# A change to a kernel

A Trainium2 kernel in raw Bass. Each change is traced through the code before it is run; then its result is given, and at the end why.

## The inputs

From the reference program:

~~~python
kernel_name = 'mk_decoder_postln_d2_seqx_r4_c6d460'
~~~

The reference program's inputs, by name, type and shape:

~~~text
x: float32 [4, 512, 512]
ctx_1024: float32 [4, 512, 256]
L0_attn_q_w: float32 [512, 512]
L0_attn_q_b: float32 [512]
L0_attn_k_w: float32 [512, 512]
L0_attn_k_b: float32 [512]
L0_attn_v_w: float32 [512, 512]
L0_attn_v_b: float32 [512]
L0_attn_o_w: float32 [512, 512]
L0_attn_o_b: float32 [512]
L0_xattn_in_proj_w: float32 [512, 256]
L0_xattn_conv_w: float32 [512, 1, 4]
L0_xattn_conv_b: float32 [512]
L0_xattn_x_proj_w: float32 [48, 512]
L0_xattn_dt_proj_w: float32 [512, 16]
L0_xattn_dt_proj_b: float32 [512]
L0_xattn_A_log: float32 [512, 16]
L0_xattn_D: float32 [512]
L0_ffn_w_fc: float32 [1280, 512]
L0_ffn_w_proj: float32 [512, 1280]
L1_attn_weight_qkv: float32 [768, 512]
L1_attn_weight_proj: float32 [512, 512]
L1_xattn_Wq: float32 [512, 2048]
L1_xattn_Wk: float32 [256, 2048]
L1_xattn_Wv: float32 [256, 2048]
L1_xattn_Wo: float32 [2048, 512]
L1_xattn_gq: float32 [128]
L1_xattn_gk: float32 [128]
L1_ffn_lut: float32 [16]
L1_ffn_gate_idx: int32 [1376, 512]
L1_ffn_up_idx: int32 [1376, 512]
L1_ffn_down_idx: int32 [512, 1376]
~~~

## The kernel

This version passes the check below. Parts that the changes do not touch are left out, as marked.

~~~python
from contextlib import ExitStack
import numpy as np
import concourse.bass as bass
from concourse import mybir
F32 = mybir.dt.float32
F32R = mybir.dt.float32r
I32 = mybir.dt.int32
U32 = mybir.dt.uint32
ALU = mybir.AluOpType
ACT = mybir.ActivationFunctionType
AX = mybir.AxisListType
P = 128
B, S, D = 4, 512, 512
KD = D // P
NT = S // P
# ... lines 16 to 23 left out
KVH, QPK = 4, 4
# ... lines 25 to 40 left out
START = 1
STORED0 = 16
def after(c, per, k):
    return c * per + k
# ... lines 45 to 48 left out
        self.nc, self.at = nc, at
    def __call__(self, name, shape, dt=F32):
        t = self.nc.alloc_sbuf_tensor_at(name, shape, dt, offset=self.at)
        size = 4
        for n in shape[1:]:
            size *= n
        self.at += (size + 31) // 32 * 32
        return t
def build(nc, io, stages=5):
    x_in, out = io["x"], io["out"]
    bc_dram = nc.dram_tensor("bc_dram", [B, 2, NST, S], F32).ap()
    w_dram = nc.dram_tensor("w_dram", [NIDX], F32).ap()
    wq_dram = nc.dram_tensor("wq_dram", [XH, P, 2 * KD * P], F32).ap()
    wkv_dram = nc.dram_tensor("wkv_dram", [XH // 4, 2, P, 2 * KC * 4 * XD], F32).ap()
    kept = [nc.dram_tensor(f"x{n}_dram", [B, S, D], F32).ap() for n in range(1, 6)]
    with ExitStack() as ctx:
        sems = []
        def sem(name):
            sems.append(ctx.enter_context(nc.semaphore(name)))
            return sems[-1]
        bank = [ctx.enter_context(nc.psum_tensor(f"bank{i}", [P, 512], F32)) for i in range(8)]
        sb = Space(nc, 16512)
        ident = sb("ident", [P, P])
        ones = sb("ones", [P, P])
        blockmask = sb("blockmask", [P, P])
        hmask = sb("hmask", [P, 4, H0])
        hexp = sb("hexp", [H0, D])
        xc = sb("xc", [P, 2, NT, D])
        xT_at = sb.at
        xT = sb("xT", [P, KD, S])
        xo = sb("xo", [P, NT, D])
# ... lines 80 to 86 stand in the diff
        passed = sem("passed")
        ones_set = sem("ones_set")
        x_loaded = [sem("x_loaded0"), sem("x_loaded1")]
        ln_sum = sem("ln_sum")
        ln_stats = sem("ln_stats")
# ... lines 92 to 97 stand in the diff
        a_done = sem("a_done")
        v_full = sem("v_full")
        stage_loaded = [sem(f"stage_loaded{n}") for n in range(5)]
        down_loaded = [sem(f"down_loaded{n}") for n in range(4)]
        TILES4 = {}
        def list4(*names):
            for name in names:
                TILES4[name] = len(TILES4)
        list4(*[("k", 0, t) for t in range(NT)], *[("v", 0, t) for t in range(NT)], *[("x", k) for k in range(KD)],
              ("q", 0), ("kT", 0))
        for hh in range(XH):
            if hh + 1 < XH:
                list4(("q", hh + 1))
            if hh:
                list4(("o", hh - 1))
            if hh % 4 == 1 and hh // 4 < 3:
                list4(*[("v", hh // 4 + 1, t) for t in range(NT)])
            if hh + 1 < XH:
                list4(("kT", hh + 1))
            list4(*[("pT", hh, k) for k in range(NT)])
            if hh % 4 == 2 and hh // 4 < 3:
                list4(*[("k", hh // 4 + 1, t) for t in range(NT)])
        list4(("o", XH - 1))
        USES = {}
        def list0(*names):
            for name in names:
                USES[name] = len(USES)
        list0(*[("in", 0, n) for n in range(KI)], *[("x", 0, k) for k in range(KD)], ("xdbl", 0),
              *[("dt", 0, n) for n in range(KI)], ("v", 0, 0), ("v", 0, 1), ("v", 0, 2))
        for c in range(B):
            more = c + 1 < B
# ... lines 129 to 177 left out
            for b in range(1, B):
                list3(("at", c, b))
                if c + 1 < B:
                    list3(*[("qkv", c + 1, b - 1, n) for n in range(2)])
            if c + 1 < B:
                list3(*[("qkv", c + 1, B - 1, n) for n in range(2)])
        PER_A = [0, 4 + KF0, 16, len(TILES4), 4 + KF1]
        RING = [2, 4, 4, 3, 4]
        PER_V = [0, 4, 4, 4 * XH + 4, KF1 + 4]
        PER_T = [8, 4, 4, 4, 4]
        A0, V0, T0 = ([sum(per[:n]) * B for n in range(6)] for per in (PER_A, PER_V, PER_T))
        L0 = [16 * n for n in (16, 2, 2, 2, 2)]
        def x_count(n, i):
            return 16 * (n * B // 2 + i + 1)
        def hold(eng):
            eng.sem_inc(passed, 1)
        def ln_first(dve, T, k, free, psum, x, scalar=None):
            dve.wait_ge(ln_out, START + free)
            if scalar is None:
                dve.tensor_tensor(rsum[:, k, :], psum, x, ALU.add).then_inc(ln_sum, 1)
            else:
                dve.scalar_tensor_tensor(rsum[:, k, :], psum, scalar, x, ALU.mult, ALU.add)\
                    .then_inc(ln_sum, 1)
            dve.wait_ge(ln_sum, START + T + 1)
            dve.bn_stats(st6[:, k, 0:6], rsum[:, k, :]).then_inc(ln_stats, 1)
            dve.wait_ge(ln_stats, START + T + 1)
            hold(dve)
            dve.bn_aggr(mv[:, k, :], st6[:, k, 0:6]).then_inc(ln_moments, 1)
        def ln_pool(pool, T, k):
            pool.wait_ge(ln_moments, START + T + 1)
            hold(pool)
# ... lines 209 to 214 stand in the diff
                              ALU.subtract, ALU.mult).then_inc(ln_out, 1)
        s1 = Space(nc, shared_end)
        wq = s1("wq", [P, KD, D]); wk = s1("wk", [P, KD, D])
        wv = s1("wv", [P, KD, D]); wo = s1("wo", [P, KD, D])
        w_in = s1("w_in", [P, KC, DI])
        w_xp = s1("w_xp", [P, KI, DTR + 2 * NST])
        w_dt = s1("w_dt", [DTR, DI])
        qb = s1("qb", [P, KD]); qbn = s1("qbn", [P, KD])
        rows = s1("rows", [6, D], F32R); pick = s1("pick", [6, 3, P], F32R); parts = s1("parts", [6, 4])
        diagD = s1("diagD", [P, KI, P])
        cw = s1("cw", [P, KI, KW]); cb = s1("cb", [P, KI])
        dtb = s1("dtb", [P, KI]); Dc = s1("Dc", [P, KI])
        A = s1("A", [P, KI, NST])
        ctxT = s1("ctxT", [P, KC, S])
        u = s1("u", [P, KI, S]); dt = s1("dt", [P, 2, KI, S]); du = s1("du", [P, KI, S])
        Bb = s1("Bb", [P, 2, 2, S]); Cb = s1("Cb", [P, 2, 2, S])
        h = s1("h", [P, HR, 2, S]); yacc = s1("yacc", [P, KI, S])
        xdbl = s1("xdbl", [DTR + 2 * NST, S])
        qp = s1("qp", [P, KD, S])
        kp = s1("kp", [P, NT, D])
        va = s1("va", [P, NT, 4, P + 2])
        kvb = s1("kvb", [P, 4, P]); ksb = s1("ksb", [P, 4, H0])
        zr = s1("zr", [H0, S]); zT = s1("zT", [P, NT, H0])
        er = s1("er", [P, 2, 2, S])
        x1 = xo
        rows_in = zr
        e_t = yacc
        one_e = kp
        ctx_loaded = sem("ctx_loaded"); w_in_loaded = sem("w_in_loaded"); columns_loaded = sem("columns_loaded")
        dt_loaded = sem("dt_loaded"); wq_loaded = sem("wq_loaded"); wv_loaded = sem("wv_loaded"); wk_loaded = sem("wk_loaded")
        wo0_loaded = sem("wo0_loaded"); rows_loaded = sem("rows_loaded"); ident_loaded = sem("ident_loaded")
# ... lines 246 to 269 left out
        hr = s2("hr", [P, 2, S]); h2 = s2("h2", [P, 2, S])
        x_hi = s2("x_hi", [P, KD, S], F32R); x_lo = s2("x_lo", [P, KD, S], F32R)
        tneg = Space(nc, s2.at)("tneg", [P, KD * F0])
        s2h = Space(nc, shared_end)
        h_hi = s2h("h_hi", [P, KF0, S], F32R); h_lo = s2h("h_lo", [P, KF0, S], F32R)
# ... lines 275 to 285 left out
        at3T = s3("at3T", [P, KD, S])
# ... lines 287 to 297 left out
        oT = s4("oT", [P, XH, S]); woh = s4("woh", [P, 2, D])
# ... lines 299 to 302 left out
        w_hi3 = Space(nc, s4.at)("w_hi3", [P, 2, D], F32R); q4 = s4("q4", [P, 2, S])
        sq = s4("sq", [P, S])
        w_lo3 = Space(nc, s4.at)("w_lo3", [P, 2, D], F32R); kr = s4("kr", [P, 2, S])
        rq = s4("rq", [P, 2, 2, 4]); kss = s4("kss", [P, NT, 4])
        o_hi3 = Space(nc, s4.at)("o_hi3", [P, 2, S], F32R); o_lo3 = Space(nc, s4.at + 2 * 4 * S)("o_lo3", [P, 2, S], F32R)
        p4 = s4("p4", [P, NT, S]); pT = s4("pT", [P, NT, S])
# ... lines 309 to 312 left out
        ctx4 = s4("ctx4", [P, KC, S]); g2 = s4("g2", [P, 4]); lut = s4("lut_sb", [P, LUT])
        ctx_hi = s4("ctx_hi", [P, KC, S], F32R); ctx_lo = s4("ctx_lo", [P, KC, S], F32R)
        x_hi3 = Space(nc, xT_at)("x_hi3", [P, KD, S], F32R); x_lo3 = s4("x_lo3", [P, KD, S], F32R)
# ... lines 316 to 340 left out
        y_hi = Space(nc, xT_at)("y_hi", [P, KD, S], F32R); y_lo = s5("y_lo", [P, KD, S], F32R)
        w_rounded = sem("w_rounded"); gate_split = sem("gate_split"); up_split = sem("up_split"); y_split = sem("y_split")
        sg = s5("sg", [P, 2, S]); h5 = s5("h5", [P, 2, S])
        h5_hi = s5("h5_hi", [P, HR5, S], F32R); h5_lo = s5("h5_lo", [P, HR5, S], F32R)
# ... lines 345 to 363 left out
        def _(sp):
            def load_chunk(n, c, p, view):
                if n in (1, 4):
                    sp.wait_ge(stored, STORED0 + 16 * (n - 1) * B + 16 * (c + 1))
                sp.wait_ge(ln_sum, START + T0[n] + after(c, PER_T[n], -PER_T[n]))
                sp.dma_start(xc[:, p, :, :], view(kept[n - 1], c)).then_inc(x_loaded[p], 16)
            def weights(n, dst, src):
                sp.dma_start(dst[:], src.rearrange("(k p) n -> p k n", p=P)).then_inc(stage_loaded[n], 16)
# ... lines 372 to 374 left out
            def load_w(dst, name, loaded):
                sp.dma_start(dst[:], io[name].rearrange("(k p) n -> p k n", p=P)).then_inc(loaded, 16)
# ... lines 377 to 382 left out
            for dst, name in ((qb, "q_b"), (cb, "conv_b"), (dtb, "dt_b"), (Dc, "D")):
                sp.dma_start(dst[:], io[name]).then_inc(columns_loaded, 16)
# ... lines 385 to 393 left out
            for dst, name in ((blockmask, "c_block"), (hmask, "c_hmask")):
                sp.dma_start(dst[:], io[name]).then_inc(consts_in, 16)
            load_w(wq, "wq", wq_loaded)
            load_w(wo, "wo", wo0_loaded)
            for c in range(B):
# ... lines 399 to 406 left out
                hold(sp)
# ... lines 408 to 422 left out
            if stages >= 3:
                sp.wait_ge(stored, STORED0 + 32 * B)
                for c in range(B):
                    load_chunk(2, c, c % 2, places_of)
            if stages >= 4:
# ... lines 428 to 487 left out
                for c in range(B):
                    for p in (c % 2,):
                        sp.wait_ge(stored, STORED0 + 48 * B)
# ... lines 491 to 534 left out
            sp.wait_ge(stored, STORED0 + 16 * B * stages)
        @block.tensor
        def _(pe):
            def group(dst, pairs, inc=None):
                for k, (l, r) in enumerate(pairs):
                    m = pe.matmul(dst, l, r, start=(k == 0), stop=(k == len(pairs) - 1))
# ... lines 541 to 555 left out
            def use(*name):
                k = USES[name]
                for last, n in USES.items():
                    if n == k - 2:
                        pe.wait_ge(*FREED[last])
# ... lines 561 to 595 left out
            def keys_values(c, n, gs):
# ... lines 597 to 600 left out
                for a, g in enumerate(gs):
                    dst = d[:, a * (P + 2):(a + 1) * (P + 2)]
                    group(dst, [(kp[:, t, g * P:(g + 1) * P], va[:, t, g, :]) for t in range(NT)], bank_full if g in (2, 3) else None)
# ... lines 604 to 655 left out
            pe.wait_ge(stored, STORED0)
# ... lines 657 to 793 left out
            if stages >= 4:
# ... lines 795 to 801 left out
                for c in range(B):
                    for i, p in ((c // 2, c % 2),):
# ... lines 804 to 807 left out
                        def three4(dst, pairs, inc):
                            for n, (l, r) in enumerate(pairs):
                                m = pe.matmul(dst, l, r, start=(n == 0), stop=(n == len(pairs) - 1))
# ... lines 811 to 929 left out
            if stages >= 5:
                def three(c, dst, w_hi, w_lo, f0, fw, inc):
                    for k in range(KD):
                        pe.wait_ge(a_done, START + A0[4] + after(c, PER_A[4], k + 1))
                        pe.matmul(dst, w_hi[:, k, f0:f0 + fw], y_hi[:, k, :], start=(k == 0), stop=False)
                        pe.matmul(dst, w_lo[:, k, f0:f0 + fw], y_hi[:, k, :], start=False, stop=False)
                    for k in range(KD):
                        pe.wait_ge(y_split, START + after(c, KD, k + 1))
                        m = pe.matmul(dst, w_hi[:, k, f0:f0 + fw], y_lo[:, k, :], start=False, stop=(k == KD - 1))
# ... lines 939 to 976 left out
        def _(act):
# ... lines 978 to 980 left out
            def bring(dst, src, **more):
                act.activation(dst, src, ACT.Copy, **more).then_inc(a_done, 1)
# ... lines 983 to 992 left out
            def exp_relu(j, name, bias, minus):
                d, free = full(*name)
                act.wait_ge(qk_ready, START + max(0, j - 1))
                act.activation(er[:, j % 2, 0, :], d[:, :], ACT.Relu, scale=-1.0, bias=minus).then_inc(neg_ready, 1)
                act.activation(er[:, j % 2, 1, :], d[:, :], ACT.Relu, bias=bias).then_inc(free, 1)
                act.wait_ge(neg_ready, START + j + 1)
                act.activation(er[:, j % 2, 0, :], er[:, j % 2, 0, :], ACT.Exp, scale=-1.0).then_inc(e_ready, 1)
            def query(c, n):
                exp_relu(8 * c + 4 + n, ("q", c, n), qb[:, n:n + 1], qbn[:, n:n + 1])
            def key(c, t):
                exp_relu(8 * c + t, ("k", c, t), 0.0, 0.0)
            def value(c, t):
                d, free = full("v", c, t)
                act.activation(va[:, t, :, 0:P], d[:, :].rearrange("p (g e) -> p g e", g=4), ACT.Copy).then_inc(free, 1)
            def gate_u(c):
                for et in range(KI):
                    act.wait_ge(*FREED["in", c, et])
                    act.activation(u[:, et, :], u[:, et, :], ACT.Silu, bias=cb[:, et:et + 1]).then_inc(u_ready, 1)
            def copy_xdbl(c):
                d, free = full("xdbl", c)
                act.wait_ge(xdbl_stored, START + 16 * c)
                act.activation(xdbl[:, :], d[0:DTR + 2 * NST, :], ACT.Copy).then_inc(free, 1)
                act.wait_ge(*FREED["xdbl", c])
                act.sem_inc(xdbl_copied, 1)
                act.dma_start(bc_dram[bass.ds(c, 1), :, :, :].rearrange("a e n s -> (a e n) s"),
                              xdbl[DTR:DTR + 2 * NST, :]).then_inc(xdbl_stored, 16)
            def relu_abs(c, et):
                d, free = full("dt", c, et)
                act.activation(dt[:, c % 2, et, :], d[:, :], ACT.Relu, bias=dtb[:, et:et + 1])
                act.activation(e_t[:, et, :], d[:, :], ACT.Abs, bias=dtb[:, et:et + 1]).then_inc(free, 1)
            def exp_pair(c, m):
                act.wait_ge(*FREED["dt", c, 2 * m])
                act.wait_ge(*FREED["dt", c, 2 * m + 1])
                act.activation(e_t[:, 2 * m:2 * m + 2, :], e_t[:, 2 * m:2 * m + 2, :], ACT.Exp, scale=-1.0).then_inc(sp_e, 1)
            def plus_one(c, m):
                act.wait_ge(sp_e, START + after(c, 2, m + 1))
                act.activation(one_e[:, 2 * m:2 * m + 2, :], e_t[:, 2 * m:2 * m + 2, :], ACT.Identity, bias=1.0).then_inc(sp_p, 1)
# ... lines 1030 to 1035 stand in the diff
                    act.wait_ge(dt_ready, START + after(c + 1, 2, 2))
                for m in range(2):
                    act.activation(yacc[:, 2 * m:2 * m + 2, :], x1[:, 2 * m:2 * m + 2, :], ACT.Silu).then_inc(silu_ready, 1)
            for k in range(KD):
                turned(0, k)
            gate_u(0)
            act.wait_ge(rows_loaded, START + 48)
            act.activation(rows[:, :], rows_in[0:6, :], ACT.Copy).then_inc(rows_hi, 1)
            copy_xdbl(0)
            for et in range(KI):
                relu_abs(0, et)
            for m in range(2):
                exp_pair(0, m)
            for m in range(2):
                plus_one(0, m)
            logs(0)
            value(0, 0)
            value(0, 1)
            for c in range(B):
                more = c + 1 < B
                for U in range(NU):
                    w, et = unit_of(U)
                    if w == 0:
                        act.wait_ge(dt_ready, START + after(c, 2, et // 2 + 1))
                    for n in range(2):
                        G = 2 * (c * NU + U) + n
                        act.wait_ge(scanned, START + max(0, G - 1))
                        act.activation(bank[2 + n][:, :], dt[:, c % 2, et, :], ACT.Exp,
                                       scale=A[:, et, 2 * w + n:2 * w + n + 1]).then_inc(dA_ready, 1)
                        if n == 0:
                            if U == 0:
                                value(c, 2)
                            if U == 1:
                                value(c, 3)
                            if U == 16 and more:
                                turned(c + 1, 0)
                            if U == 18 and more:
                                turned(c + 1, 1)
                            if U == 20:
                                d, free = full("zt", c)
                                act.activation(zr[:, :], d[0:H0, :], ACT.Copy).then_inc(free, 1)
                                if more:
                                    turned(c + 1, 3)
                            if U in (20, 21) and more:
                                relu_abs(c + 1, 2 * U - 40)
                            if U in (22, 23):
                                act.wait_ge(qk_ready, START + after(c, 8, 8))
                                for g in (2 * U - 44, 2 * U - 43):
                                    d, free = full("spread", c, g)
                                    act.activation(er[:, g // 2, g % 2, :], d[:, :], ACT.Copy).then_inc(free, 1)
# ... lines 1086 to 1091 stand in the diff
                                key(c, U - 4)
                            if U == 8:
                                key(c, 3)
                            if U in (10, 12, 14):
                                query(c, (U - 10) // 2)
                            if U == 15:
                                query(c, 3)
                            if U == 13 and more:
                                gate_u(c + 1)
                            if U == 18 and more:
                                copy_xdbl(c + 1)
                                turned(c + 1, 2)
                            if U in (20, 21) and more:
                                relu_abs(c + 1, 2 * U - 39)
                            if U in (22, 23) and more:
                                exp_pair(c + 1, U - 22)
                            if U == 24 and more:
                                plus_one(c + 1, 1)
                            if U == 26 and more:
                                logs(c + 1)
                            if U == 31:
                                if more:
                                    value(c + 1, 0)
                                    value(c + 1, 1)
                                gate_x1(c)
            if stages >= 2:
                act.wait_ge(y_added, START + after(B, NU, 0))
                act.wait_ge(fc_loaded, START + 16)
                act.activation(wabs[:, :], w1[:, :, :].rearrange("p k n -> p (k n)"), ACT.Abs, accum_out=am[:, 0, 0:1])\
                    .then_inc(abs_sum, 1)
                act.wait_ge(abs_sum, START + 1)
# ... lines 1123 to 1131 left out
                for c in range(B):
                    for p in (c % 2,):
# ... lines 1134 to 1136 left out
                        for f in range(KF0):
                            d = filled(1, c, 4 + f)
                            act.wait_ge(h2_ready, START + after(c, KF0, max(0, f - 1)))
                            act.activation(hr[:, f % 2, :], d[:, :], ACT.Relu, scale=am[:, 1, 0:1]).then_inc(a_done, 1)
# ... lines 1141 to 1145 left out
            if stages >= 3:
                act.wait_ge(a_full, START + A0[2])
                for dst, name in ((wqkv, "wqkv"), (wpr, "wpr")):
                    act.dma_start(dst[:], io[name].rearrange("(k p) n -> p k n", p=P)).then_inc(stage_loaded[2], 16)
# ... lines 1150 to 1163 left out
                def exps(c, b):
                    s = sce[:, b * H0:(b + 1) * H0, 0:b + 1]
                    act.wait_ge(sm_sub, START + after(c, B, b + 1))
                    act.activation(s, s, ACT.Exp, scale=float(HD) ** -0.5).then_inc(sm_exp, 1)
# ... lines 1168 to 1197 left out
            if stages >= 4:
                act.wait_ge(stage_loaded[3], START + L0[3])
                for c in range(B):
                    for p in (c % 2,):
# ... lines 1202 to 1216 left out
                        def turned_keys(hh):
                            act.wait_ge(g2_ready, START + 1)
                            bring(kr[:, hh % 2, :], got("kT", hh), scale=g2[:, 2:3])
                        def exps(hh):
                            for t in range(NT):
                                act.wait_ge(nmax_ready, START + after(c, 4 * XH, 4 * hh + t + 1))
                                act.activation(p4[:, t, :], bank[4 + t][:, :], ACT.Exp, bias=sm4[:, 4 + t:5 + t],
                                               scale=rq[:, hh % 2, 1, t:t + 1], accum_out=sm4[:, 8 + t:9 + t]).then_inc(p_exp, 1)
# ... lines 1225 to 1336 left out
        def _(dve):
            def norms(n, c, psum_of, x_of, dst_of, k0, v0, scalar=None, between=()):
# ... lines 1339 to 1341 left out
                def last(t):
                    ln_last(dve, T0[n] + after(c, PER_T[n], k0 + t), t % 2, dst_of(t))
# ... lines 1344 to 1346 left out
                for t in range(1, NT):
                    first(t)
                    last(t - 1)
                last(NT - 1)
# ... lines 1351 to 1354 left out
            dve.tensor_scalar(A[:, :, :], A[:, :, :], -1.0, None, ALU.mult).then_inc(A_neg, 1)
            dve.tensor_scalar(qbn[:, :], qb[:, :], -1.0, None, ALU.mult).then_inc(A_neg, 1)
# ... lines 1357 to 1359 left out
            def conv(c, et):
                d, free = full("in", c, et)
                dve.wait_ge(du_ready, START + after(c, KI, 0))
                dve.tensor_scalar(u[:, et, :], d[:, :], cw[:, et, KW - 1:KW], None, ALU.mult).then_inc(conv_step, 1)
                for j in range(KW - 2, -1, -1):
                    late = KW - 1 - j
                    dve.wait_ge(conv_step, START + after(c, 3 * KI, 3 * et + late))
                    dve.scalar_tensor_tensor(u[:, et, late:], d[:, 0:S - late], cw[:, et, j:j + 1], u[:, et, late:],
                                             ALU.mult, ALU.add).then_inc(conv_step if j else free, 1)
            def elu(j, dst):
                dve.wait_ge(e_ready, START + j + 1)
                dve.tensor_tensor(dst, er[:, j % 2, 0, :], er[:, j % 2, 1, :], ALU.add).then_inc(qk_ready, 1)
# ... lines 1372 to 1388 left out
                    dve.tensor_tensor(dt[:, c % 2, two, :], dt[:, c % 2, two, :], e_t[:, two, :], ALU.add).then_inc(dt_ready, 1)
            def unit(c, U):
                w, et = unit_of(U)
                G, W = c * NU + U, c * NW + w
                s = G % HR
                dve.wait_ge(dBu_ready, START + G + 1)
                for n in range(2):
                    dve.wait_ge(dA_ready, START + 2 * G + n + 1)
                    dve.tensor_tensor_scan(h[:, s, n, :], bank[2 + n][:, :], h[:, s, n, :], 0.0,
                                           ALU.mult, ALU.add).then_inc(scanned, 1)
                if et == 0:
                    dve.wait_ge(c_loaded[w % 2], START + 16 * (W // 2 + 1))
                dve.wait_ge(scanned, START + 2 * G + 2)
                dve.tensor_tensor(h[:, s, :, :], h[:, s, :, :], Cb[:, w % 2, :, :], ALU.mult).then_inc(hC_ready, 1)
            def key_value(c, g):
                d, free = full("kv", c, g // 3)
                a = g % 3 * (P + 2)
                dve.tensor_tensor(kvb[:, g, :], d[:, a:a + P], blockmask[:, :], ALU.mult).then_inc(kv_masked, 1)
                m = dve.tensor_tensor(ksb[:, g, :], hmask[:, g, :], d[:, a + P:a + P + 1].to_broadcast([P, H0]), ALU.mult)
                if g >= 2:
                    m.then_inc(free, 1)
            def normalise(c):
                d, free = full("z", c)
                zf = zT[:, :, :].rearrange("p t n -> p (t n)")
                dve.tensor_scalar(zf, d[:, 0:NT * H0], 1e-6, None, ALU.add).then_inc(free, 1)
                dve.wait_ge(*FREED["z", c])
                dve.reciprocal(zf, zf).then_inc(z_ready, 1)
            def attended(c, g):
                d, free = full("at", c, g)
                dve.wait_ge(*FREED["spread", c, g])
                dve.tensor_tensor(er[:, g // 2, g % 2, :], d[:, :], er[:, g // 2, g % 2, :], ALU.mult).then_inc(free, 1)
# ... lines 1420 to 1428 stand in the diff
                    dve.wait_ge(silu_ready, START + after(c, 2, et // 2 + 1))
                    dve.tensor_tensor(yacc[:, et, :], bank[4 + et][:, :], yacc[:, et, :], ALU.mult).then_inc(y_gated, 1)
            def first_gated(c, t):
                d, _ = full("yt", c, t)
                ln_first(dve, after(c, 8, 4 + t), t % 2, after(c, 8, 4 + max(0, t - 1)), d[:, :], x1[:, t, :])
            def last_gated(c, t):
                ln_last(dve, after(c, 8, 4 + t), t % 2, xo[:, t, :])
            for et in range(KI):
                conv(0, et)
            dve.wait_ge(ident_loaded, START + 16)
            dve.tensor_reduce(parts[:, 0:1], ident[0:6, 1:6:2], AX.X, ALU.add).then_inc(parts_set, 1)
            dve.tensor_reduce(parts[:, 1:4], ident[0:6, 0:6].rearrange("p (j e) -> p j e", e=2), AX.X, ALU.add).then_inc(parts_set, 1)
            dve.wait_ge(parts_set, START + 2)
            dve.tensor_scalar(parts[:, 0:1], parts[:, 0:1], -1.0, None, ALU.mult).then_inc(parts_set, 1)
            for j in range(3):
                dve.tensor_scalar(pick[:, j, :], ones[0:6, :], parts[:, 1 + j:2 + j], None, ALU.mult)
            for et in range(KI):
                dve.tensor_scalar(diagD[:, et, :], ident[:, :], Dc[:, et:et + 1], None, ALU.mult).then_inc(D_ready, 1)
            dve.wait_ge(parts_set, START + 3)
            dve.wait_ge(rows_hi, START + 1)
            dve.scalar_tensor_tensor(rows[:, :], rows[:, :], parts[:, 0:1], rows_in[0:6, :], ALU.mult, ALU.add).then_inc(rows_ready, 1)
            dve.wait_ge(consts_in, START + 32)
            for m in range(2):
                minus_rest(0, m)
            logs_rest(0)
            add_relu(0)
            for c in range(B):
                more = c + 1 < B
                for U in range(NU):
                    unit(c, U)
                    if U == 0 and c:
                        gated(c - 1)
# ... lines 1461 to 1475 stand in the diff
                        key(c, U - 4)
                    if U == 8:
                        key(c, 3)
                    if U in (5, 7, 9, 11) and more:
                        conv(c + 1, (U - 5) // 2)
                    if U in (10, 12, 14):
                        query(c, (U - 10) // 2)
                    if U == 15:
                        query(c, 3)
                    if U == 15:
                        for g in range(3):
                            key_value(c, g)
                    if U == 16:
                        key_value(c, 3)
                    if U == 18:
                        normalise(c)
                    if U in (23, 24):
                        attended(c, 2 * U - 46)
                        attended(c, 2 * U - 45)
                    if U == 24 and more:
                        minus_rest(c + 1, 0)
                        minus_rest(c + 1, 1)
                    if U == 27 and more:
                        logs_rest(c + 1)
                    if U == 28 and more:
# ... lines 1501 to 1508 stand in the diff
                first_gated(B - 1, t)
                last_gated(B - 1, t - 1)
            last_gated(B - 1, NT - 1)
            if stages >= 2:
                def x_rest(c):
                    for k in range(KD):
                        dve.wait_ge(a_done, START + A0[1] + after(c, PER_A[1], k + 1))
                        dve.tensor_tensor(x_lo[:, k, :], bank[k][:, :], x_hi[:, k, :], ALU.subtract).then_inc(x_split, 1)
                dve.wait_ge(abs_all, START + 1)
                dve.tensor_scalar(am[:, 1, 0:2], bank[6][:, 0:2], 1.0 / (D * F0), 1e-5, ALU.mult, ALU.max).then_inc(thr_set, 1)
                dve.wait_ge(thr_set, START + 1)
                dve.tensor_scalar(am[:, 1, 2:4], am[:, 1, 0:2], 0.7, None, ALU.mult).then_inc(thr_set, 1)
                dve.wait_ge(thr_set, START + 2)
                dve.tensor_scalar(am[:, 0, 2:4], am[:, 1, 2:4], -1.0, None, ALU.mult).then_inc(thr_set, 1)
                dve.wait_ge(thr_set, START + 3)
                for n, w, q in ((0, w1, q1), (1, w2, q2)):
                    wf = w[:, :, :].rearrange("p k n -> p (k n)")
                    dve.wait_ge(abs_sum, START + 2)
                    dve.wait_ge(tern, START + n)
                    dve.tensor_scalar(tneg[:, :], wf, am[:, 0, 2 + n:3 + n], None, ALU.is_lt).then_inc(tern_n, 1)
                    dve.wait_ge(tern_n, START + n + 1)
                    if n == 0:
                        x_rest(0)
                    dve.scalar_tensor_tensor(q[:, :, :].rearrange("p k n -> p (k n)"), wf, am[:, 1, 2 + n:3 + n], tneg[:, :],
                                             ALU.is_gt, ALU.subtract).then_inc(tern, 1)
                for c in range(B):
                    for p in (c % 2,):
                        def rest(f):
                            dve.wait_ge(h_rounded, START + after(c, KF0, f + 1))
                            dve.tensor_tensor(h_lo[:, f, :], h2[:, f % 2, :], h_hi[:, f, :], ALU.subtract).then_inc(h_ready, 1)
                        for f in range(KF0):
                            dve.wait_ge(a_done, START + A0[1] + after(c, PER_A[1], 4 + f + 1))
                            dve.wait_ge(h_ready, START + after(c, KF0, max(0, f - 1)))
                            dve.tensor_tensor(h2[:, f % 2, :], hr[:, f % 2, :], hr[:, f % 2, :], ALU.mult).then_inc(h2_ready, 1)
# ... lines 1543 to 1547 left out
                        dve.wait_ge(stored, STORED0 + 16 * B + 16 * c)
                        norms(1, c, lambda t: bank[4 + t][:, :], lambda t: xc[:, p, t, :], lambda t: xo[:, t, :], 0, 0,
                              scalar=am[:, 1, 1:2])
            if stages >= 3:
                dve.wait_ge(stage_loaded[2], START + L0[2])
                for c in range(B):
                    for p in (c % 2,):
# ... lines 1555 to 1571 left out
                        def attend(c, b):
# ... lines 1573 to 1578 left out
                            dve.tensor_tensor(s, s, r.rearrange("p (n a) -> p n a", a=1).to_broadcast([P, H0, b + 1]),
                                              ALU.mult).then_inc(p3_ready, 1)
# ... lines 1581 to 1583 left out
                            dst = at3[:, b, :].rearrange("p (g r d) -> p g r d", g=KVH, r=QPK)
                            dve.tensor_tensor(dst, weight(b, 0), part(c, 0, (QPK + 1) * HD, 1).to_broadcast([P, KVH, QPK, HD]), ALU.mult)\
                                .then_inc(at_first, 1)
                            dve.wait_ge(at_first, START + after(c, B, b + 1))
                            for a in range(1, b + 1):
# ... lines 1589 to 1591 left out
                                dve.tensor_tensor(dst, dst, pv[:, n % 2, :, :, :], ALU.add).then_inc(at_added, 1)
# ... lines 1593 to 1596 left out
                        def last(t):
                            ln_last(dve, T0[2] + after(c, PER_T[2], t), t % 2, xo[:, t, :])
# ... lines 1599 to 1608 left out
                        dve.wait_ge(stored, STORED0 + 32 * B + 16 * c)
                        last(0)
# ... lines 1611 to 1615 left out
                        last(1)
# ... lines 1617 to 1621 left out
                        last(2)
# ... lines 1623 to 1625 left out
                        last(3)
            if stages >= 4:
                dve.wait_ge(stage_loaded[3], START + L0[3])
                dve.tensor_tensor(g2[:, 2:3], g2[:, 0:1], g2[:, 1:2], ALU.mult).then_inc(g2_ready, 1)
# ... lines 1630 to 1634 left out
                def look_up(c, hh):
# ... lines 1636 to 1647 left out
                    for b in range(1, 4):
                        dve.wait_ge(lut_step, START + n0 + done)
                        hold(dve)
# ... lines 1651 to 1665 left out
                for c in range(B):
                    for p in (c % 2,):
                        def key_norms(g):
                            for t in range(NT):
# ... lines 1670 to 1672 left out
                                dve.wait_ge(ln_out, START + T0[3] + after(c, 4, 0))
                                dve.tensor_tensor(rsum[:, t % 2, :], kt4[:, t, :], kt4[:, t, :], ALU.mult).then_inc(k_square, 1)
                                dve.wait_ge(k_square, START + after(c, 16, n + 1))
                                dve.tensor_reduce(kss[:, t, :], rsum[:, t % 2, :].rearrange("p (n d) -> p n d", d=XD), AX.X, ALU.add)\
                                    .then_inc(k_sum, 1)
                            dve.wait_ge(k_sum, START + after(c, 16, 4 * g + 4))
                            dve.tensor_scalar(kss[:, :, :], kss[:, :, :], 1.0 / XD, LN_EPS, ALU.mult, ALU.add).then_inc(k_mean, 1)
                        def key_scale(g):
                            dve.wait_ge(k_pow, START + after(c, 4, g + 1))
                            for t in range(NT):
                                v = kt4[:, t, :].rearrange("p (n d) -> p n d", d=XD)
                                dve.tensor_tensor(v, v, kss[:, t, :].rearrange("p (n a) -> p n a", a=1).to_broadcast([P, 4, XD]),
                                                  ALU.mult).then_inc(k_scaled, 1)
                        def query_mean(hh):
                            dve.wait_ge(rq_full, START + after(c, XH, hh + 1))
                            dve.wait_ge(p_exp, START + after(c, 4 * XH, max(0, 4 * hh - 4)))
                            dve.tensor_scalar(rq[:, hh % 2, 0, :], bank[3][:, 0:4], 1.0 / XD, LN_EPS, ALU.mult, ALU.add).then_inc(rq_raw, 1)
# ... lines 1690 to 1719 left out
                        for hh in range(XH):
                            for t in range(NT):
# ... lines 1722 to 1727 left out
                                dve.scalar_tensor_tensor(sm4[:, 4 + t:5 + t], sm4[:, t:t + 1], -1.0, rq[:, hh % 2, 1, t:t + 1],
                                                         ALU.mult, ALU.mult).then_inc(nmax_ready, 1)
                            for t in range(NT):
# ... lines 1731 to 1734 left out
                                dve.tensor_scalar(p4[:, t, :], p4[:, t, :], sm4[:, 12 + t:13 + t], None, ALU.mult).then_inc(p_ready, 1)
# ... lines 1736 to 1757 left out
                        dve.wait_ge(stored, STORED0 + 48 * B + 16 * c)
                        norms(3, c, lambda t: bank[4 + t][:, :], lambda t: xc[:, p, t, :], lambda t: xo[:, t, :], 0, 4 * XH)
            if stages >= 5:
                for c in range(B):
                    for p in (c % 2,):
                        for f, f0, fw in tiles(F1):
                            dve.wait_ge(a_done, START + A0[4] + after(c, PER_A[4], 4 + f + 1))
                            dve.wait_ge(v_full, START + V0[4] + after(c, PER_V[4], f + 1))
                            dve.tensor_tensor(h5[0:fw, f % 2, :], bank[2 + f % 2][0:fw, :], sg[0:fw, f % 2, :], ALU.mult).then_inc(h5_ready, 1)
# ... lines 1767 to 1775 left out
                        dve.wait_ge(stored, STORED0 + 64 * B + 16 * c)
                        norms(4, c, lambda t: bank[4 + t][:, :], lambda t: xc[:, p, t, :], lambda t: xo[:, t, :], 0, KF1)
        @block.gpsimd
        def _(pool):
            def store_chunk(n, c):
                view = places_of if n == 2 else rows_of
                pool.wait_ge(ln_out, START + T0[n] + after(c, PER_T[n], PER_T[n]))
                pool.dma_start(view(kept[n] if n + 1 < stages else out, c), xo[:, :, :]).then_inc(stored, 16)
            for one in sems:
                if one is not stored:
                    pool.sem_inc(one, START)
            pool.dma_start(hexp[:, :], io["c_hexp"]).then_inc(stored, 16)
            pool.wait_ge(ones_set, START + 1)
            def inputs(c, et):
                pool.wait_ge(dt_ready, START + after(c, 2, et // 2 + 1))
                pool.wait_ge(u_ready, START + after(c, KI, KI))
                if c:
                    pool.wait_ge(dBu_ready, START + c * NU - KI + et + 1)
                pool.tensor_tensor(du[:, et, :], dt[:, c % 2, et, :], u[:, et, :], ALU.mult).then_inc(du_ready, 1)
            def input_of(c, U):
                w, et = unit_of(U)
                G, W = c * NU + U, c * NW + w
                if et == 0:
                    pool.wait_ge(b_loaded[w % 2], START + 16 * (W // 2 + 1))
                if w == 0:
                    pool.wait_ge(du_ready, START + after(c, KI, et + 1))
                pool.wait_ge(y_added, START + max(0, G - HR + 1))
                pool.wait_ge(hC_ready, START + max(0, G - 2))
                pool.tensor_tensor(h[:, G % HR, :, :], du[:, et:et + 1, :].to_broadcast([P, 2, S]),
                                   Bb[:, w % 2, :, :], ALU.mult).then_inc(dBu_ready, 1)
            for et in range(KI):
                inputs(0, et)
# ... lines 1808 to 1819 stand in the diff
                if c + 1 < B:
                    for et in range(KI):
                        inputs(c + 1, et)
            for t in range(3, 8):
                ln_pool(pool, after(B - 1, 8, t), t % 2)
            store_chunk(0, B - 1)
            def scores_of(c, b):
                for a in range(b + 1):
                    m = pairs_to(b) + a
                    if a == 0:
                        pool.wait_ge(a_done, START + A0[2] + TILES3["qkv", c, b, 1] + 1)
                    pool.wait_ge(sc_ready, START + after(c, PAIRS, max(0, m - 1)))
                    pool.tensor_tensor(prod[:, m % 2, :, :, :], part(c, b, 0, QPK),
                                       part(c, a, QPK * HD, 1).to_broadcast([P, KVH, QPK, HD]), ALU.mult).then_inc(pr_ready, 1)
            def values_of(c, b):
                for a in range(1, b + 1):
                    m = adds_to(b) + a - 1
                    pool.wait_ge(p3_ready, START + after(c, B, b + 1))
                    pool.wait_ge(at_added, START + after(c, ADDS, max(0, m - 1)))
                    pool.tensor_tensor(pv[:, m % 2, :, :, :], weight(b, a),
                                       part(c, a, (QPK + 1) * HD, 1).to_broadcast([P, KVH, QPK, HD]), ALU.mult).then_inc(pv_ready, 1)
            def attention(c):
                if c == 0:
                    scores_of(0, 0)
                    scores_of(0, 1)
                    scores_of(0, 2)
                    values_of(0, 1)
                values_of(c, 2)
                scores_of(c, 3)
                ln_pool(pool, T0[2] + after(c, PER_T[2], 0), 0)
                values_of(c, 3)
                if c + 1 < B:
                    scores_of(c + 1, 0)
                ln_pool(pool, T0[2] + after(c, PER_T[2], 1), 1)
                if c + 1 < B:
                    scores_of(c + 1, 1)
                ln_pool(pool, T0[2] + after(c, PER_T[2], 2), 0)
                if c + 1 < B:
                    values_of(c + 1, 1)
                    scores_of(c + 1, 2)
                ln_pool(pool, T0[2] + after(c, PER_T[2], 3), 1)
                store_chunk(2, c)
            def cross(c):
# ... lines 1863 to 1867 left out
                for hh in range(XH):
# ... lines 1869 to 1872 left out
                    hold(pool)
                    pool.tensor_scalar(r[:, 1, :], r[:, 0, :], float(XD) ** -0.5, None, ALU.mult).then_inc(rq_pow, 1)
                    if hh % 4 == 3 and hh < XH - 1:
                        key_rms(hh // 4 + 1)
                for t in range(NT):
                    ln_pool(pool, T0[3] + after(c, PER_T[3], t), t % 2)
                store_chunk(3, c)
            for n in range(1, min(stages, 5)):
# ... lines 1881 to 1888 left out
                with pool.Fori(0, B // 2) as i:
                    for p in range(2):
                        c = 2 * i + p
                        for t in range(NT):
                            ln_pool(pool, T0[n] + after(c, PER_T[n], t), t % 2)
                        store_chunk(n, c)
def kernel(**inp):
# ... lines 1896 to 1907 left out
    host = {k: arr(v).T for k, v in turned.items()} | {k: arr(v) for k, v in plain.items()}
    for k in ("q_b", "conv_b", "dt_b", "D"):
        host[k] = host[k].reshape(KD, P).T
# ... lines 1911 to 1914 left out
    host["idx"] = np.concatenate([arr(f"L1_ffn_{n}_idx").T.reshape(-1) for n in ("gate", "up", "down")]).reshape(UNITS, P, UL)
# ... lines 1916 to 1923 left out
    io["out"] = nc.dram_tensor("out_x", [B, S, D], F32, kind="ExternalOutput").ap()
# ... lines 1925 to 1927 left out
~~~

## The check

Each version is built for the chip and then run in the instruction-level simulator with its race detector on. The run must end, and the outputs must be finite and agree with the reference within bounds. A version can fail by a data race, a semaphore race, a deadlock, NaN or inf, wrong values, a read of memory that it has not written, or a refusal by the build. The simulator fills memory that was never written with NaN and refuses most reads of bytes that still belong to an earlier tile.

## Change 1, to the kernel above

~~~diff
--- before.py
+++ after.py
@@ -80,7 +80,7 @@
         rsum = sb("rsum", [P, 2, D])
         st6 = sb("st6", [P, 2, 8])
         mv = sb("mv", [P, 2, 2])
-        rstd = sb("rstd", [P, 2, 2])
+        rstd = sb("rstd", [P, 2, 4])
         mhalf = sb("mhalf", [P, 16])
         shared_end = sb.at
         consts_in = sem("consts_in")
@@ -92,6 +92,7 @@
         ln_moments = sem("ln_moments")
         ln_eps = sem("ln_eps")
         ln_rstd = sem("ln_rstd")
+        ln_shift = sem("ln_shift")
         ln_out = sem("ln_out")
         stored = sem("stored")
         a_full = sem("a_full")
@@ -209,6 +210,14 @@
             pool.tensor_scalar(rstd[:, k, 1:2], mv[:, k, 1:2], LN_EPS, None, ALU.add).then_inc(ln_eps, 1)
             pool.wait_ge(ln_eps, START + T + 1)
             pool.tensor_tensor(rstd[:, k, 0:1], rstd[:, k, 1:2], mhalf[:, 0:1], ALU.pow).then_inc(ln_rstd, 1)
+        def ln_pool_shift(pool, T, k, S):
+            ln_pool(pool, T, k)
+            pool.wait_ge(ln_rstd, START + T + 1)
+            hold(pool)
+            pool.tensor_scalar(rstd[:, k, 2:3], mv[:, k, 0:1], rstd[:, k, 0:1], -1.0, ALU.mult, ALU.mult).then_inc(ln_shift, 1)
+        def ln_last_act(act, S, k, dst):
+            act.wait_ge(ln_shift, START + S + 1)
+            act.activation(dst, rsum[:, k, :], ACT.Identity, scale=rstd[:, k, 0:1], bias=rstd[:, k, 2:3]).then_inc(ln_out, 1)
         def ln_last(dve, T, k, dst):
             dve.wait_ge(ln_rstd, START + T + 1)
             dve.tensor_scalar(dst, rsum[:, k, :], mv[:, k, 0:1], rstd[:, k, 0:1],
@@ -1030,6 +1039,11 @@
             def logs(c):
                 act.wait_ge(sp_s, START + after(c, 2, 2))
                 act.activation(one_e[:, :, :], one_e[:, :, :], ACT.Ln).then_inc(sp_l, 1)
+            def last(c, t):
+                act.wait_ge(stored, STORED0 + 16 * c)
+                ln_last_act(act, 8 * c + t, t % 2, x1[:, t, :])
+            def last_gated(c, t):
+                ln_last_act(act, 8 * c + 4 + t, t % 2, xo[:, t, :])
             def gate_x1(c):
                 act.wait_ge(ln_out, START + after(c, 8, 4))
                 if c + 1 < B:
@@ -1086,6 +1100,14 @@
                             if U == 24 and more:
                                 plus_one(c + 1, 0)
                         else:
+                            if U == 3 and c:
+                                last_gated(c - 1, 0)
+                                last_gated(c - 1, 1)
+                            if U == 5 and c:
+                                last_gated(c - 1, 2)
+                                last_gated(c - 1, 3)
+                            if U in range(28, 32):
+                                last(c, U - 28)
                             if U == 3:
                                 key(c, 0)
                             if U in (5, 6):
@@ -1420,9 +1442,6 @@
             def first(c, t):
                 d, _ = full("out", c, t)
                 ln_first(dve, after(c, 8, t), t % 2, after(c, 8, max(0, t - 1)), d[:, :], xc[:, c % 2, t, :])
-            def last(c, t):
-                dve.wait_ge(stored, STORED0 + 16 * c)
-                ln_last(dve, after(c, 8, t), t % 2, x1[:, t, :])
             def gated(c):
                 for et in range(KI):
                     dve.wait_ge(y_added, START + after(c, NU, NU - KI + et + 1))
@@ -1461,15 +1480,9 @@
                     if U == 1 and c:
                         first_gated(c - 1, 0)
                         first_gated(c - 1, 1)
-                    if U == 2 and c:
-                        last_gated(c - 1, 0)
-                        last_gated(c - 1, 1)
                     if U == 3 and c:
                         first_gated(c - 1, 2)
                         first_gated(c - 1, 3)
-                    if U == 4 and c:
-                        last_gated(c - 1, 2)
-                        last_gated(c - 1, 3)
                     if U == 3:
                         key(c, 0)
                     if U in (5, 6):
@@ -1501,8 +1514,6 @@
                         add_relu(c + 1)
                     if U in range(26, 30):
                         first(c, U - 26)
-                    if U in range(27, 31):
-                        last(c, U - 27)
             gated(B - 1)
             first_gated(B - 1, 0)
             for t in range(1, NT):
@@ -1808,12 +1819,12 @@
             for c in range(B):
                 for U in range(NU):
                     if U in (29, 30, 31):
-                        ln_pool(pool, after(c, 8, U - 29), (U - 29) % 2)
+                        ln_pool_shift(pool, after(c, 8, U - 29), (U - 29) % 2, 8 * c + U - 29)
                     if U == 0 and c:
-                        ln_pool(pool, after(c - 1, 8, 3), 1)
+                        ln_pool_shift(pool, after(c - 1, 8, 3), 1, 8 * (c - 1) + 3)
                     if U in (4, 6) and c:
-                        ln_pool(pool, after(c - 1, 8, U), 0)
-                        ln_pool(pool, after(c - 1, 8, U + 1), 1)
+                        ln_pool_shift(pool, after(c - 1, 8, U), 0, 8 * (c - 1) + U)
+                        ln_pool_shift(pool, after(c - 1, 8, U + 1), 1, 8 * (c - 1) + U + 1)
                     if U == 8 and c:
                         store_chunk(0, c - 1)
                     input_of(c, U)
~~~

### Trace

1. The hunks in order.
 - `rstd` goes from `[P, 2, 2]` to `[P, 2, 4]` (SBUF).
 - New semaphore `ln_shift`.
 - New helpers `ln_pool_shift` (Pool: writes `rstd[:, k, 2:3]`, increments `ln_shift`) and `ln_last_act` (ACT: reads `rsum`, `rstd`; increments `ln_out`).
 - New ACT functions `last` and `last_gated`, writing `x1` and `xo`.
 - ACT calls in the `n == 1` branch: `last_gated` at U = 3 and 5 when `c`, `last` at U = 28 to 31.
 - DVE loses `last`, its calls at U = 27 to 30, and the `last_gated` calls at U = 2 and 4.
 - Pool's calls at U = 29, 30, 31, 0, 4 and 6 become `ln_pool_shift`.

2. Space. The old `rstd` is 2·2·4 = 16 bytes per partition, the new one 2·4·4 = 32. `Space` rounds with `(size + 31) // 32 * 32`, so both take 32 bytes and `shared_end` does not move. Column 3 is never read.

3. Operands. The Pool instruction takes `mv[:, k, 0:1]` as tensor, `rstd[:, k, 0:1]` as a per-partition scalar and the immediate -1.0; all are in SBUF, which Pool can reach. It gives -mean·rstd. ACT computes `func(scale * in + bias)`, and the Trainium skill's ScalarE page allows scale and bias as `[128,1]` operands. With Identity the result is rsum·rstd - mean·rstd, the value DVE's subtract and multiply gave, up to rounding.

4. Does Pool read `rstd[:, k, 0:1]` before its own power instruction has landed? `pool.wait_ge(ln_rstd, START + T + 1)` stands between them, and `ln_rstd` is incremented by that power instruction. `mv` is covered by the earlier wait on `ln_moments` in `ln_pool`. Closed.

5. Can slot k be overwritten while ACT still reads it? `ln_first` begins with `dve.wait_ge(ln_out, START + free)`. For tile 2 free is 8c+1, so tile 0, the previous user of slot 0, is complete. For tile 5 free is 8c+4, so tile 3 of slot 1 is complete. For tile 1 free is 8c, which covers tile 7 of the chunk before. `rsum`, `mv` and `rstd` of a slot are all rewritten downstream of that wait, and `ln_out` now increments on the ACT instruction that reads them. Closed.

6. Are ACT's reads and writes ordered? `ln_shift` follows `ln_moments`, which follows `ln_sum`, so `rsum` is complete. `last` also keeps the wait `STORED0 + 16 * c`, so chunk c-1 has left `xo` before `x1` (the same tensor) is overwritten. `last_gated(c-1, t)` overwrites `xo[:, t]`, which DVE reads in `first_gated`; that read increments `ln_sum`, upstream of `ln_shift`. `gate_x1` read `x1` earlier, and its `silu_ready` was waited for in `gated(c-1)` before `first_gated`. Closed for the printed accesses.

7. Does an ordinary chunk circulate, or does moving the calls to ACT form a cycle at once? Take c = 0.
 - DVE does `first(0, 0)` after unit 26 and `first(0, 1)` after unit 27.
 - ACT at U = 28, n = 1 has already issued both exponentials of unit 28, then waits for `ln_shift` START+1. Pool supplies it at U = 29, after `input_of(0, 28)`, which needs `hC_ready` for only 26 units.
 - DVE after unit 28 waits in `first(0, 2)` for `ln_out` START+1, given by that ACT instruction.
 - ACT at U = 29 and 30 is served by Pool at U = 30 and 31 in the same way.

8. ACT at U = 31 runs `last(0, 3)`, waiting for START + 4 on `ln_shift`. Pool finishes `input_of(0, 31)` and `inputs(1, et)`. The latter needs `dt_ready` for chunk 1, from `add_relu` at DVE U = 28, whose `logs(1)` ACT issued at U = 26. Pool then reaches `if U == 0 and c` with c = 1 and calls `ln_pool_shift(..., 8 * 0 + 3)`. DVE's `first(0, 3)` at U = 29 needed only `ln_out` START+2. So `ln_shift` reaches START+4 and ACT proceeds to `gate_x1(0)`. No cycle here.

9. The gated tiles of chunk 0 run during c = 1. DVE does tiles 4 and 5 at U = 1. ACT at U = 3, n = 1 waits for `ln_shift` START+5 and START+6; Pool gives both at U = 4 after `input_of(1, 3)`. DVE's `first_gated(0, 2)` at U = 3 waits for `ln_out` START+5, which ACT gives. Unit 3's two `dA_ready` increments precede ACT's wait. U = 5 on ACT pairs with U = 6 on Pool likewise. `store_chunk(0, 0)` at U = 8 waits for `ln_out` START+8, which is met. Chunks 1 and 2 repeat this.

10. Last trip, c = B-1 = 3. Which `ln_shift` increments exist? Chunks 0, 1 and 2 give 8 each: tiles 0 to 2 at U = 29 to 31, tile 3 at the next U = 0, tiles 4 and 5 at U = 4, tiles 6 and 7 at U = 6. That is 24. Chunk 3 gives tiles 0, 1, 2 at U = 29, 30, 31, making 27. There is no fifth pass with `U == 0 and c`.

11. The tail after the Pool loop is outside the hunk and unchanged: `for t in range(3, 8):` `ln_pool(pool, after(B - 1, 8, t), t % 2)`. This is `ln_pool`, which increments `ln_eps` and `ln_rstd` only. Tile 3 of chunk 3 therefore gets no shift and no `ln_shift` increment.

12. Who waits for it? ACT's `if U in range(28, 32): last(c, U - 28)` has no condition on `more`. At c = 3, U = 31 it runs `last(3, 3)` with S = 27, and `act.wait_ge(ln_shift, START + S + 1)` asks for START + 28. The semaphore stops at START + 27. The only other addition is the START of the initial loop, already included in that base.

13. Could DVE's tail supply `ln_out` for tile 3 instead? DVE retains `last_gated(B-1, t)` for tiles 4 to 7, which matches plain `ln_pool` for those four. DVE's `last` was deleted with its call at U = 30, so nothing else normalises tile 3. `first_gated(B-1, 0)` waits for `ln_out` START + 8·3 + 4 = START + 28, and only 27 tiles have been counted.

14. Consequence: ACT stands on `ln_shift` START+28 and never reaches `gate_x1(3)`. DVE stands in `gated(3)` on `silu_ready`. Pool stands on `ln_moments` for tile 4, so `store_chunk(0, 3)` never issues. Nothing later can release ACT, since Pool has no other `ln_shift` increment.

15. Weighing. Slot reuse, operands, space and the first three chunks close on printed waits. The certain fault is the tail `ln_pool` for tile 3 of the last chunk: 27 increments against a wait for 28, on every schedule. No earlier failure appears in the printed lines, so the forecast is a hang at the end of the first stage.

Verdict before the run: it deadlocks (chance of passing: 3 in 100).

### Result

The version deadlocked.

~~~text
DeadlockException: Deadlock detected!
simulate(): machine quiescent with 10 timeline(s) still parked — deadlock:
  The program has branches, so an instruction said to be still to come may never run.
  Core 0: ACT is stuck at I-13161 (Activation, kernel.py:220): ln_shift (Sem110) is 28 and must be >= 29. Everything found on this core that adds to it has run; PL I-25070 (TensorScalarPtr, kernel.py:217) is the last in program order.
  Core 0: SP is stuck at I-353 (DMACopy, kernel.py:378): ln_sum (Sem105) is 29 and must be >= 33. DVE I-17656 (TensorTensor, kernel.py:198) would add 1, but comes 8 instructions after I-17644, where DVE is stuck; 67 more instructions would add to it.
  Core 0: DVE is stuck at I-17644 (TensorTensor, kernel.py:1449): silu_ready (Sem170) is 7 and must be >= 8. ACT I-13163 (Activation, kernel.py:1052) would add 1, but comes 2 instructions after I-13161, where ACT is stuck; 1 more instruction would add to it.
  Core 0: PL is stuck at I-25080 (EventSemaphore, just before kernel.py:210): ln_moments (Sem107) is 29 and must be >= 30. DVE I-17661 (BNStatsAggregate, kernel.py:206) would add 1, but comes 11 instructions after I-17644, where D
~~~

## Trying a fix

Steps 10 to 12 found this fault: ACT at `kernel.py:220` sees `ln_shift` at 28 and needs 29, which is START plus 27 against START plus 28. The tail must shift tile 3 only, since DVE still normalises tiles 4 to 7. The message is cut in its PL line.

~~~diff
--- before.py
+++ after.py
@@ -1832,5 +1832,6 @@
                     for et in range(KI):
                         inputs(c + 1, et)
-            for t in range(3, 8):
+            ln_pool_shift(pool, after(B - 1, 8, 3), 1, 8 * (B - 1) + 3)
+            for t in range(4, 8):
                 ln_pool(pool, after(B - 1, 8, t), t % 2)
             store_chunk(0, B - 1)
~~~

Pool now gives the 28th shift. Its `ln_moments` comes from `first(3, 3)` at U = 29, so no new cycle forms. ACT then raises `ln_out` to START + 28 and reaches `gate_x1(3)`; DVE finishes tiles 4 to 7, ordered after that count. `ln_eps` and `ln_rstd` keep one increment per tile. What remains is a hidden race in left-out lines, or rounding from the rewritten normalisation; both look small. Chance of passing: 87 in 100.

The patched version passed the check.

The pass confirms that the missing producer was the fault and that the left-out lines hide no second one in the simulator; the forecast's worry about them rested on lines not printed. The patched version was not run on a chip. It cures the fault: Pool computes tile 3's bias and gives the missing increment. Nothing of the change is given up, and the last chunk's tiles 4 to 7 stay on DVE as the change left them.

## Why change 1 failed

A wait for a count can pass only if the code supplies that many increments; the rule decides here through the code's own counts. The Trainium skill's page on debugging hangs names unsatisfiable semaphore waits as a cause, so a chip would hang too (not run).

Before the change the tail was sound: DVE's `last` waited for `stored` and for `ln_rstd`, which plain `ln_pool` supplies.

The trace in hindsight. The forecast was right, and steps 10 to 12 decided it. Step 14's picture of the stalled engines matches the message.

Step 11 is false where it says plain `ln_pool` "increments `ln_eps` and `ln_rstd` only": its `hold(pool)` also adds 1 to `passed`. The finding is unaffected, since `ln_shift` is still not touched.

Step 5 is false where it counts `mv` among what the ACT instruction reads: that instruction reads `rsum` and `rstd`, and Pool's shift reads `mv`. The slot is still safe, since ACT waits for the `ln_shift` increment of that Pool instruction before it raises `ln_out`.

Step 7 names only `hC_ready` for `input_of(0, 28)`; that call also waits on `y_added`, whose threshold uses `HR`, defined in a left-out line. Step 6 closes only the printed accesses.

The failing run settles step 7's doubt of progress, as ACT reached chunk 3's tile 3; the patched version's pass, with the race detector on, settles both doubts for the whole run in the simulator.

To carry over. When a change makes a step of a software-pipelined loop signal a new semaphore, count the increments through the code after the loop too, and match them with every wait of the consumer, its last trip included.
